# A change to a kernel

A Trainium2 kernel in raw Bass. Each change is traced through the code before it is run; then its result is given, and at the end why.

## The inputs

The reference program's inputs, by name, type and shape:

~~~text
x: float32 [6250, 128]
src: int32 [200000]
dst: int32 [200000]
L0_gnn_kernel: float32 [256, 128]
L0_gnn_bias: float32 [128]
L1_gnn_Wq: float32 [128, 128]
L1_gnn_bq: float32 [128]
L1_gnn_Wk: float32 [128, 128]
L1_gnn_bk: float32 [128]
L1_gnn_Wv: float32 [128, 128]
L1_gnn_bv: float32 [128]
L1_gnn_gamma: float32 [128]
L1_gnn_beta: float32 [128]
~~~

## The kernel

This version passes the check below. Parts that the changes do not touch are left out, as marked.

~~~python
from contextlib import ExitStack
import numpy as np
import concourse.bass as bass
from concourse import mybir
P = 128
FP32 = mybir.dt.float32
BF16 = mybir.dt.bfloat16
FP16 = mybir.dt.float16
I32 = mybir.dt.int32
ALU = mybir.AluOpType
ACT = mybir.ActivationFunctionType
AX = mybir.AxisListType
N_NODES = 6250
N_EDGES = 200000
D = 128
# ... lines 16 to 18 left out
BINS = -(-N_NODES // P)
# ... lines 20 to 25 left out
T = 122
CHUNKS = -(-COLS // T)
# ... lines 28 to 30 left out
RANK_GROUPS = -(-BINS // RB)
PB = 6
OB = 42
ROWLEN = RB * T
BIG = 32768
tiles_of = lambda k: min(T, COLS - k * T)
pieces = lambda n, m: [(a, min(a + m, n)) for a in range(0, n, m)]
G = 3
slot_tiles = lambda k: -(-(min((k + 1) * T * P, N_EDGES) - k * T * P) // P)
# ... lines 40 to 47 left out
ROW = 3 * D + 2
W0 = D + 1
PAIRS = -(-BINS // 2)
LOT = 8
LOTS = -(-BINS // LOT)
TILES = (N_EDGES + BINS * (P - 1)) // P
RUN = T * P
CAPT = -(-(N_EDGES + RUN + P) // P)
LOCAL = P * P + RUN
# ... lines 57 to 64 left out
NT = 4
NODE_STEPS = -(-BINS // NT)
class Count:
    def __init__(self, sem):
        self.sem, self.n = sem, 0
    def inc(self, ins, by=1):
        ins.then_inc(self.sem, by)
        self.n += by
        return self.n
def build(nc, x, src, dst, k0, b0, wq, bq, wk, bk, wv, bv, gamma, beta, out):
    def sb(name, shape, dt):
        return nc.sbuf_tensor(name, shape, dt).__enter__()
    def sbp(phase, name, shape, dt):
        return phase.enter_context(nc.sbuf_tensor(name, shape, dt))
    def sem(name):
        return nc.semaphore(name).__enter__()
# ... lines 81 to 88 stand in the diff
    kv_d = dram("kv_table", [NODE_SLOTS, 2 * D], FP32)
    bank = [nc.psum_tensor(f"bank{i}", [P, 512], FP32).__enter__() for i in range(8)]
    ident = sb("ident", [P, P], FP32)
    identb = sb("identb", [P, P], BF16)
    iota1 = sb("iota1", [P, P], FP32)
# ... lines 94 to 102 left out
    vT = sbp(placed, "vT", [P, CHUNKS, P], FP32)
    nat_row = sbp(placed, "nat_row", [P, TT], I32)
# ... lines 105 to 113 left out
    iota_l = sbp(sorting, "iota_l", [P, P], FP16)
# ... lines 115 to 124 left out
    s_zero = sem("s_zero")
# ... lines 126 to 128 left out
    zeros = vT[:, :, :].rearrange("p a b -> p (a b)")
    zero_h = zeros[0:2 * RANK_GROUPS, 0:ROWLEN // 2].bitcast(FP16)
    with ExitStack() as phase:
        src_i = sbp(phase, "src_i", [P, COLS], I32)
        dst_e = sbp(phase, "dst_e", [P, COLS], I32)
        tmp_i = sbp(phase, "tmp_i", [P, COLS], I32)
# ... lines 135 to 139 left out
        with nc.Block() as block:
            c_pool = Count(sem("s_const"))
            @block.sync
            def _(sp):
                sp.wait_ge(s_pad, 2)
                with nc.allow_non_contiguous_dma("the last edges, one to a partition"):
                    for a, t in ((src, src_i), (dst, dst_e)):
                        sp.dma_start(t[:, 0:FULL], a[0:FULL * P].rearrange("(p c) -> p c", c=FULL))\
                          .then_inc(s_edge, 16)
                        sp.dma_start(t[0:TAIL, FULL:FULL + 1],
                                     a[FULL * P:N_EDGES].rearrange("(p c) -> p c", c=1)).then_inc(s_edge, 16)
                sp.wait_ge(s_xpad, 1)
                head = (BINS - 1) * P
                sp.dma_start(xs0[:, 0:BINS - 1, :],
                             x[0:head, :].rearrange("(n p) f -> p n f", p=P)).then_inc(s_x, 16)
                sp.dma_start(xs0[0:LAST_NODES, BINS - 1, :], x[head:N_NODES, :]).then_inc(s_x, 16)
            @block.scalar
            def _(a):
                for i, w in enumerate((wq, wk, wv)):
                    a.dma_start(wn[:, i, :], w).then_inc(s_wl, 16)
                a.dma_start(k0_s[:, :, :], k0.rearrange("(t p) f -> p t f", p=P)).then_inc(s_wl, 16)
                a.wait_ge(s_wl, 16 * 4)
            @block.gpsimd
            def _(g):
                iota = lambda t, **k: c_pool.inc(g.iota(t, allow_small_or_imprecise_dtypes=True, **k))
                iota(iota_b[:, :, :], pattern=[[1, BINS], [0, OB]], base=0, channel_multiplier=0)
                c_pool.inc(g.memset(earlier[:, :], 1.0))
                c_pool.inc(g.memset(ident[:, :], 0.0))
                c_pool.inc(g.memset(ones_b[:, :], 1.0))
                after(g, c_pool)
                c_pool.inc(g.affine_select(out=ident[:, :], in_=ident[:, :], compare_op=ALU.not_equal,
                                           fill=1.0, base=0, pattern=[[-1, P]], channel_multiplier=1))
                c_pool.inc(g.affine_select(out=earlier[:, :], in_=earlier[:, :], compare_op=ALU.is_gt, fill=0.0,
                                           base=0, pattern=[[1, P]], channel_multiplier=-1))
                g.memset(zeros, 0.0).then_inc(s_zset, 1)
                c_pool.inc(g.memset(acc[:, :, D:W0], 1.0))
                iota(iota_l[:, :], pattern=[[1, P]], base=0, channel_multiplier=0)
                iota(iota1[:, :], pattern=[[1, P]], base=1, channel_multiplier=0)
                iota(tcol_less[:, :], pattern=[[1, 1]], base=-1, channel_multiplier=1)
                iota(tcol[:, :], pattern=[[1, 1]], base=0, channel_multiplier=1)
                after(g, c_pool)
            @block.vector
            def _(v):
                c = Count(sem("s_v1"))
                v.memset(src_i[:, FULL:COLS], PAD_SRC).then_inc(s_pad, 1)
                v.memset(dst_e[:, FULL:COLS], 0).then_inc(s_pad, 1)
                v.memset(xs0[:, BINS - 1, :], 0.0).then_inc(s_xpad, 1)
                v.wait_ge(s_edge, 64)
                v.wait_ge(s_pad, 2)
                c.inc(v.tensor_scalar(out=tmp_i[:, :], in0=src_i[:, :], scalar1=7, scalar2=None,
                                      op0=ALU.arith_shift_right))
                after(v, c)
                c.inc(v.tensor_copy(bin_b[:, :], tmp_i[:, :]))
                c.inc(v.tensor_scalar(out=src_i[:, :], in0=src_i[:, :], scalar1=P - 1, scalar2=None,
                                      op0=ALU.bitwise_and))
                after(v, c)
                c.inc(v.tensor_scalar(out=tmp_i[:, :], in0=dst_e[:, :], scalar1=10, scalar2=None,
                                      op0=ALU.arith_shift_right))
                c.inc(v.tensor_scalar(out=src_i[:, :], in0=src_i[:, :], scalar1=8.0, scalar2=8.0,
                                      op0=ALU.mult, op1=ALU.add))
                c.inc(v.tensor_scalar(out=dst_e[:, :], in0=dst_e[:, :], scalar1=1023, scalar2=None,
                                      op0=ALU.bitwise_and))
                after(v, c)
                c.inc(v.tensor_tensor(out=pcs[:, 1, :], in0=src_i[:, :], in1=tmp_i[:, :], op=ALU.add))
                c.inc(v.tensor_copy(pcs[:, 0, :], dst_e[:, :]))
                after(v, c)
    with ExitStack() as phase:
# ... lines 207 to 221 left out
        rows = sbp(phase, "rows", [2 * RANK_GROUPS, 2, RB, T], FP16)
        posg = table("posg", [RANK_GROUPS, T], FP32)
        pos = table("pos", [T], FP32)
        pos_i = table("pos_i", [T], I32)
        dig_i = table("dig_i", [3, T], I32)
        dig = table("dig", [3, T], FP16)
        oh_j = table("oh_j", [JS, T], FP16)
        oh_w = table("oh_w", [BLK, T], FP16)
        pw = table("pw", [2, BLK, T], FP16)
# ... lines 231 to 234 left out
        v_i = table("v_i", [P], I32)
        dst0 = table("dst0", [2, P], I32)
        vt_i = table("vt_i", [P], I32)
        rT = table("rT", [P], BF16)
        te_i = table("te_i", [BINS - 1], I32)
# ... lines 240 to 247 left out
        slot_f = sbp(phase, "slot_f", [1, INC], I32)
        slot_row = sbp(phase, "slot_row", [1, 2, INC], I32)
        bin0_row = sbp(phase, "bin0_row", [1, 2, INC], I32)
# ... lines 251 to 254 left out
        rest = table("rest", [4, 2, D], FP32)
        hk3 = table("hk3", [2 * LOT, ROW], BF16)
# ... lines 257 to 260 left out
        run_row = sbp(phase, "run_row", [1, 2, 2, BINS], I32)
        end_row = sbp(phase, "end_row", [1, BINS], I32)
        tl_i = table("tl_i", [BINS], I32)
# ... lines 264 to 268 left out
        bt_i = table("bt_i", [TT], I32)
# ... lines 270 to 283 left out
        s_mid = sem("s_mid")
        s_lo = sem("s_lo")
        s_hkw = sem("s_hkw")
# ... lines 287 to 313 left out
        s_a0 = sem("s_a0")
        s_btab = sem("s_btab")
        s_bw2 = sem("s_bw2")
        s_bof = sem("s_bof")
        s_bins = sem("s_bins")
# ... lines 319 to 325 stand in the diff
        steps = [(k, a, b) for k in range(CHUNKS) for a, b in pieces(tiles_of(k), PB)]
        step0 = [sum(len(pieces(tiles_of(i), PB)) for i in range(k)) for k in range(CHUNKS + 1)]
        bins_of = pieces(BINS, RB)
        share = lambda i, n: bins_of[i * RANK_GROUPS // n:(i + 1) * RANK_GROUPS // n] if i < n else []
        group0 = [sum(groups0(i) for i in range(k)) for k in range(CHUNKS + 1)]
# ... lines 331 to 344 left out
        nodes = lambda u: range(2 * u, min(2 * u + 2, BINS))
        first_ranks = [(4 + i, bins_of[a:b]) for i, (a, b) in enumerate(pieces(RANK_GROUPS, 3))]
        NEXT = 4 + len(first_ranks)
        assert NEXT + step0[1] >= PAIRS + 5
        with nc.Block() as block:
            @block.sync
            def _(sp):
                sp.wait_ge(s_zset, 1)
# ... lines 353 to 369 stand in the diff
                    if k >= 2:
                        sp.wait_ge(s_row[k % 2], 16 * (k // 2))
                    sp.dma_start(base_d[k % 2, :, 0:BINS, 0:m].rearrange("l b t -> b l t"), hl[:, k % 2, :, 0:m])\
                      .then_inc(s_bw[k % 2], 16)
                    sp.wait_ge(s_bw[k % 2], 16 * (k // 2 + 1))
# ... lines 375 to 379 left out
                def numbers(row, top):
                    _, regs = nc.values_load_multi_w_load_instructions(
                        row, engines=[mybir.EngineType.SP], min_val=0, max_val=top,
                        skip_runtime_bounds_check_because="counts of at most N_EDGES edges, beside a bin's start")
                    return regs
                def append_runs(k):
# ... lines 386 to 399 stand in the diff
                        begin = numbers(run_row[0:1, k % 2, 0, a:b], RUN)
                        to = numbers(run_row[0:1, k % 2, 1, a:b], (BINS - 1) * CAPT * P + N_EDGES)
# ... lines 402 to 409 stand in the diff
                    if k + 2 < CHUNKS:
                        base_rows(k + 2)
                    append_runs(k)
                sp.wait_ge(s_ends, 1)
                sp.wait_ge(s_cp[(CHUNKS - 1) % 2], 16 * BINS * ((CHUNKS - 1) // 2 + 1))
                for a, b in pieces(BINS, 2 * RUN_LOT):
                    to = numbers(end_row[0:1, a:b], (BINS - 1) * CAPT * P + N_EDGES)
                    for i in range(b - a):
                        sp.dma_start(bins_d[bass.ds(to[i], P)], bins_d[BINS * CAPT * P:BINS * CAPT * P + P])\
# ... lines 419 to 423 left out
            @block.gpsimd
            def _(g):
# ... lines 426 to 428 left out
                c.inc(g.memset(hk3[:, :, 3 * D:ROW], 0.0))
# ... lines 430 to 432 left out
                c.inc(g.affine_select(out=sel[:, :, :], in_=sel[:, :, :], compare_op=ALU.not_equal,
                                      fill=128.0, base=0, pattern=[[-1, RANK_GROUPS], [0, P]],
                                      channel_multiplier=1))
                c.inc(g.memset(hk3[:, :, 3 * D:3 * D + 1], 1.0))
                after(g, c)
                c.inc(g.affine_select(out=sel[:, :, :], in_=sel[:, :, :], compare_op=ALU.not_equal,
                                      fill=1.0, base=-RANK_GROUPS, pattern=[[-1, RANK_GROUPS], [0, P]],
                                      channel_multiplier=1))
                c.inc(g.affine_select(out=rank_w[:, :], in_=earlier[:, :], compare_op=ALU.not_equal,
                                      fill=float(BIG), base=0, pattern=[[-1, P]], channel_multiplier=1))
                c.inc(g.tensor_copy(identb[:, :], ident[:, :]))
                c.inc(g.tensor_copy(tcol_b[:, :], tcol[:, :]))
                iota(bin_at[:, :], pattern=[[CAPT, BINS]], base=0, channel_multiplier=0)
# ... lines 446 to 457 stand in the diff
                    for m, (a, b) in enumerate(lots_of(k)):
                        if tile0[k] + b - 1 >= RING0:
                            g.wait_ge(s_m0, last_use(*where(tile0[k] + b - 1 - RING0)) + 1)
                        for t in range(a, b):
# ... lines 462 to 474 stand in the diff
            def _(v):
                c = Count(sem("s_v2"))
                iota_p = bank[3][:, 0:P]
                def one_hot(o, io, numbers):
                    n, m = o.shape[1], o.shape[2]
                    return v.tensor_tensor(out=o, in0=io[:, 0:n, 0:m],
                                           in1=numbers.unsqueeze(1).to_broadcast([P, n, m]), op=ALU.is_equal)
                def bins_one_hot(k, parts=range(3)):
# ... lines 483 to 485 left out
                    for j in parts:
                        if j < len(lots):
                            a, b = lots[j]
                            o, number = oh[:, k % 2, :, a:b], bin_b[:, k * T + a:k * T + b]
                            if k < 3:
                                ins = one_hot(o, iota_b, number)
                            else:
                                shape = [P, BINS, b - a]
                                ins = v.tensor_tensor(out=o, in0=iota_p[:, 0:BINS].unsqueeze(2).to_broadcast(shape),
                                                      in1=number.unsqueeze(1).to_broadcast(shape), op=ALU.is_equal)
# ... lines 496 to 508 left out
                def bases(k):
# ... lines 510 to 514 left out
                    v.tensor_scalar(out=base_i[:, 0:m], in0=bank[2][0:BINS, 0:m], scalar1=lbs[:, k:k + 1],
                                    scalar2=None, op0=ALU.add).then_inc(s_pread, 1)
# ... lines 517 to 535 left out
                def digits(k):
# ... lines 537 to 543 left out
                    c.inc(v.tensor_scalar(out=pos_i[:, 0:m], in0=pos[:, 0:m], scalar1=float(-BIG), scalar2=None,
                                          op0=ALU.add))
# ... lines 546 to 559 left out
                    c.inc(v.tensor_tensor(
                        out=pw[:, :, :, 0:m], in0=oh_w[:, :, 0:m].unsqueeze(1).to_broadcast([P, 2, BLK, m]),
                        in1=pcs[:, :, k * T:k * T + m].unsqueeze(2).to_broadcast([P, 2, BLK, m]), op=ALU.mult))
                    after(v, c)
                def values(q):
# ... lines 565 to 572 stand in the diff
                    v.tensor_tensor(
                        out=val[:, q % 2, :, :, 0:b - a],
                        in0=pw[:, :, :, a:b].rearrange("p l w t -> p (l w) t").unsqueeze(2).to_broadcast(shape),
                        in1=oh_j[:, :, a:b].unsqueeze(1).to_broadcast(shape), op=ALU.mult).then_inc(s_val, 1)
                def slots(k):
                    v.wait_ge(s_low, k + 1)
                    after(v, c)
                    v.scalar_tensor_tensor(out=vv[:, :], in0=bank[4][:, P:2 * P], scalar=1024.0, in1=low[:, :],
                                           op0=ALU.mult, op1=ALU.add).then_inc(s_v, 1)
# ... lines 582 to 586 left out
                def incidences(k):
                    after(v, c)
                    c.inc(v.tensor_scalar(out=te_i[:, :], in0=lb[:, k, 1:BINS], scalar1=float(P - 1), scalar2=None,
                                          op0=ALU.add))
# ... lines 591 to 599 left out
                    c.inc(v.tensor_scalar(out=te[:, :], in0=te_i[:, :], scalar1=-1.0, scalar2=0.0,
                                          op0=ALU.add, op1=ALU.max))
# ... lines 602 to 605 left out
                    c.inc(v.tensor_scalar(out=at_tile[:, 0, :], in0=iota_l[0:BINS, :], scalar1=lb2[:, 0:1], scalar2=None,
                                          op0=ALU.is_equal))
                    c.inc(v.tensor_scalar(out=at_tile[:, 1, :], in0=iota_l[0:BINS, :], scalar1=lb2[:, 0:1], scalar2=None,
                                          op0=ALU.is_gt))
                    v.tensor_scalar(out=from_slot[:, :].rearrange("p (w j) -> p w j", j=JS),
                                    in0=iota_l[0:BINS, :].rearrange("p (j w) -> p w j", w=BLK), scalar1=lb2[:, 1:2],
# ... lines 612 to 617 left out
                    c.inc(v.tensor_reduce(out=cuts[:, :], in_=cmp[:, :, :], axis=AX.X, op=ALU.add))
                    after(v, c)
                    c.inc(v.tensor_scalar(out=lohi[:, :], in0=cuts[:, :], scalar1=tcol[:, 0:1], scalar2=None,
                                          op0=ALU.add))
# ... lines 622 to 625 left out
                    c.inc(v.scalar_tensor_tensor(out=pick[:, :], in0=iota_i[:, :], scalar=lohi[:, 1:2],
                                                 in1=since[:, :], op0=ALU.is_le, op1=ALU.mult))
                    after(v, c)
                def runs(k):
                    c.inc(v.tensor_tensor(out=nb[:, :], in0=lb[:, k, 1:BINS + 1], in1=lb[:, k, 0:BINS],
                                          op=ALU.subtract))
# ... lines 632 to 634 left out
                    if k == 0:
                        c.inc(v.memset(cum[:, :], 0.0))
                        c.inc(v.tensor_scalar(out=bin_at[:, :], in0=bin_at[:, :], scalar1=float(P), scalar2=None,
                                              op0=ALU.mult))
                    after(v, c)
                    v.tensor_tensor(out=run_row[:, k % 2, 1, :], in0=cum[0:1, :], in1=bin_at[0:1, :], op=ALU.add)\
                     .then_inc(s_runs, 1)
                    v.wait_ge(s_runs, k + 1)
                    c.inc(v.tensor_tensor(out=cum[:, :], in0=cum[:, :], in1=nb[:, :], op=ALU.add))
                def rows_of_slots(k):
                    v.wait_ge(s_vTs, k + 1)
                    v.wait_ge(s_bins, k + 1)
                    c.inc(v.tensor_scalar(out=binT[:, :, :].rearrange("p w j -> p (w j)"), in0=bank[2][:, 384:384 + P],
                                          scalar1=tcol_less[:, 0:1], scalar2=256.0, op0=ALU.add, op1=ALU.mult))
                    c.inc(v.tensor_copy(vt_i[:, :].rearrange("p (w j) -> p w j", j=JS),
                                        vT[:, k, :].rearrange("p (j w) -> p w j", w=BLK)))
# ... lines 651 to 655 left out
                def cut_rows(k):
                    v.wait_ge(s_x0, k + 1)
                    c.inc(v.tensor_tensor(out=negx[:, k % 2, :], in0=iota_256[:, :], in1=bank[2][:, 0:INC],
                                          op=ALU.subtract))
                    c.inc(v.tensor_scalar(out=slot_f[:, :], in0=bank[2][0:1, 192:192 + INC],
                                          scalar1=float(tile0[k] % RING0), scalar2=None, op0=ALU.add))
                    c.inc(v.tensor_tensor(out=bin0_row[:, k % 2, :], in0=iota_i[0:1, :],
                                          in1=bank[2][0:1, 192:192 + INC], op=ALU.subtract))
# ... lines 664 to 667 left out
                def add(k, g):
                    i0 = g * G
                    u = group0[k] + g
                    if i0 % REGS == 0:
                        v.wait_ge(s_rows, k + 1)
                        n = min(REGS, cuts0(k) - i0)
                        _, regs[0] = nc.values_load_multi_w_load_instructions(
# ... lines 675 to 677 left out
                    for i in range(members(k, g)):
# ... lines 679 to 681 left out
                        v.tensor_tensor(out=o, in0=o, in1=bank[5 + u % 3][:, i * W0:(i + 1) * W0], op=ALU.add)\
                         .then_inc(s_a0, 1)
                def split_rest(u):
                    m = len(nodes(u))
                    v.wait_ge(s_hi, u + 1)
                    if u >= 4:
                        v.wait_ge(s_lo, u - 3)
# ... lines 689 to 705 stand in the diff
                    v.tensor_tensor(out=end_row[:, :], in0=cum[0:1, :], in1=bin_at[0:1, :], op=ALU.add)\
                     .then_inc(s_ends, 1)
                    c.inc(v.tensor_scalar(out=tl_i[:, :], in0=cum[:, :], scalar1=float(P - 1), scalar2=None,
                                          op0=ALU.add))
                    c.inc(v.memset(ones_t[:, :], 1.0))
# ... lines 711 to 716 left out
                    c.inc(v.tensor_tensor_scan(out=tend[:, :], data0=ones_t[:, :], data1=tl[:, :], initial=0.0,
                                               op0=ALU.mult, op1=ALU.add))
                    c.inc(v.tensor_scalar(out=step_b[:, :], in0=tl[:, :], scalar1=-1.0, scalar2=float(CAPT),
                                          op0=ALU.mult, op1=ALU.add))
                    after(v, c)
                    shape = [P, TT, BINS]
                    c.inc(v.tensor_tensor(out=reach[:, :, :], in0=tile_id[:, :].unsqueeze(2).to_broadcast(shape),
                                          in1=tend[:, :].unsqueeze(1).to_broadcast(shape), op=ALU.is_ge))
                    after(v, c)
                    c.inc(v.tensor_reduce(out=bt_f[:, :], in_=reach[:, :, 0:BINS - 1], axis=AX.X, op=ALU.add))
                    after(v, c)
                    v.tensor_copy(bt_i[:, :], bt_f[:, :]).then_inc(s_btab, 1)
                    c.inc(v.tensor_tensor(out=reach[:, :, :], in0=reach[:, :, :],
                                          in1=step_b[:, :].unsqueeze(1).to_broadcast(shape), op=ALU.mult))
                    after(v, c)
                    c.inc(v.tensor_reduce(out=moved[:, :], in_=reach[:, :, :], axis=AX.X, op=ALU.add))
                    after(v, c)
                    v.tensor_tensor(out=nat_row[:, :], in0=moved[:, :], in1=tile_id[:, :], op=ALU.add)\
                     .then_inc(s_nrow, 1)
                def normalise():
# ... lines 737 to 743 left out
                    v.tensor_scalar(out=rstd[:, :], in0=mv[:, :, 1], scalar1=1e-5, scalar2=None, op0=ALU.add)\
                     .then_inc(s_var0, 1)
                def scale():
# ... lines 747 to 749 left out
                    v.scalar_tensor_tensor(out=nbias[:, :], in0=mv[:, :, 0], scalar=-1.0, in1=rstd[:, :],
                                           op0=ALU.mult, op1=ALU.mult).then_inc(s_ln0, 1)
# ... lines 752 to 783 left out
                for k in range(1, CHUNKS + 1):
                    n = len(pieces(tiles_of(k), PB)) if k < CHUNKS else 0
                    for g in range(turn_groups(k)):
                        if g < groups0(k - 1):
                            add(k - 1, g)
# ... lines 789 to 815 left out
            def _(t):
# ... lines 817 to 874 left out
                def cut(k):
                    t.wait_ge(s_inc, k + 1)
                    t.matmul(bank[2][:, 0:INC], binT[:, :, :].rearrange("p w j -> p (w j)"), pick[:, :],
                             start=True, stop=False)
                    t.matmul(bank[2][:, 0:INC], rT[:, :], pick[:, :], start=False, stop=True)
                    t.matmul(bank[2][0:1, 192:192 + INC], tcol_b[:, :], pick[:, :], start=True, stop=True)\
                     .then_inc(s_x0, 1)
                regs = {}
                def sums(k, g):
                    i0 = g * G
                    u = group0[k] + g
                    if i0 % REGS == 0:
                        t.wait_ge(s_rows, k + 1)
                        n = min(REGS, cuts0(k) - i0)
                        _, regs[0] = nc.values_load_multi_w_load_instructions(
# ... lines 890 to 907 left out
                def pair(u):
                    if u < PAIRS:
# ... lines 910 to 912 left out
                        for i in range(len(nodes(u))):
                            ins = t.transpose(bank[5 + u % 2 * 2][:, i * P:(i + 1) * P], hn[:, u % 2, i, :], ident[:, :])
                        ins.then_inc(s_tr0, 1)
                    if 0 <= u - 1 < PAIRS:
                        t.wait_ge(s_hT0, u)
                        t.wait_ge(s_hi, u - 1)
                        for i in range(len(nodes(u - 1))):
# ... lines 920 to 940 left out
                cut(0)
# ... lines 942 to 948 left out
                for k in range(1, CHUNKS + 1):
                    n = len(pieces(tiles_of(k), PB)) if k < CHUNKS else 0
                    for g in range(turn_groups(k)):
# ... lines 952 to 967 left out
                        if n and g == stage_at(n, 2):
                            cut(k)
            @block.scalar
            def _(a):
# ... lines 972 to 976 left out
                def low_half(k):
                    a.wait_ge(s_plc, step0[k + 1])
                    a.wait_ge(s_v, k)
                    a.activation(low[:, :], bank[4][:, 0:P], ACT.Copy).then_inc(s_low, 1)
# ... lines 981 to 987 stand in the diff
                    u = group0[k] + g
                    if g == 0:
                        a.wait_ge(s_rows, k + 1)
                    if u >= 2:
# ... lines 992 to 1002 left out
                def pair(u):
                    if u < PAIRS:
                        if u >= 2:
                            a.wait_ge(s_tr0, u - 1)
                        for i, n in enumerate(nodes(u)):
# ... lines 1008 to 1010 left out
                    if 0 <= u - 1 < PAIRS:
                        w = u - 1
                        m = len(nodes(w))
# ... lines 1014 to 1019 left out
                    if 0 <= u - 2 < PAIRS:
                        w = u - 2
                        m = len(nodes(w))
                        hk = bank[6][:, 0:m * D].rearrange("p (a b) -> p a b", b=D)
                        a.wait_ge(s_hk, w + 1)
                        if 2 * w % LOT == 0 and 2 * w >= 2 * LOT:
                            a.wait_ge(s_hkw, 16 * (2 * w // LOT - 1))
                        a.activation(acc[:, 2 * w:2 * w + m, 0:D], hk, ACT.Copy, scale=2.0)
                        a.activation(hk3[:, 2 * w % (2 * LOT):2 * w % (2 * LOT) + m, 0:D], hk, ACT.Copy)\
                         .then_inc(s_hi, 1)
                    if 0 <= u - 4 < PAIRS:
                        w = u - 4
                        m = len(nodes(w))
                        a.wait_ge(s_rest, w + 1)
                        a.activation(hk3[:, 2 * w % (2 * LOT):2 * w % (2 * LOT) + m, D:2 * D],
                                     rest[:, w % 4, 0:m, :], ACT.Copy).then_inc(s_mid, 1)
                a.activation(bank[3][:, 0:P], iota_l[:, :], ACT.Copy).then_inc(s_num, 1)
# ... lines 1037 to 1062 left out
    xs = sb("xs", [P, BINS, D], FP32)
    hs = sb("hs", [P, BINS, D], FP32)
    bqkv = sb("bqkv", [P, 3, D], FP32)
    gam = sb("gam", [P, D], FP32)
    bet = sb("bet", [P, D], FP32)
    bin_row = sb("bin_row", [1, SLOT_TILES], I32)
    layer1 = ExitStack()
    q3 = sbp(layer1, "q3", [P, BINS, 3 * D], BF16)
    dst_i = sbp(layer1, "dst_i", [P, SLOT_TILES], I32)
    r1 = sbp(layer1, "r1", [P, SLOT_TILES], FP32)
    nat = vT
    nt = lambda k: min(NT, BINS - k * NT)
    cut = lambda k: slice(k * NT, k * NT + nt(k))
    with ExitStack() as phase:
# ... lines 1077 to 1082 left out
        n_i = sbp(phase, "n_i", [P, 4 * P], I32)
# ... lines 1084 to 1112 left out
        with nc.Block() as block:
            @block.vector
            def _(v):
                c = Count(sem("s_v4"))
                def update(k):
# ... lines 1118 to 1135 left out
                    v.tensor_scalar(out=rstd[:, cut(k)], in0=mv[:, cut(k), 1], scalar1=1e-5, scalar2=None,
                                    op0=ALU.add).then_inc(s_var1, 1)
                def scale(k):
# ... lines 1139 to 1141 left out
                    v.scalar_tensor_tensor(out=nbias[:, cut(k)], in0=mv[:, cut(k), 0], scalar=-1.0,
                                           in1=rstd[:, cut(k)], op0=ALU.mult, op1=ALU.mult).then_inc(s_ln1, 1)
# ... lines 1144 to 1171 left out
                v.memset(xs[:, BINS - 1, :], 0.0).then_inc(s_xpad2, 1)
# ... lines 1173 to 1183 left out
            def _(g):
                c = Count(sem("s_gmid"))
                def clear(k):
                    g.wait_ge(s_x1, k + 1)
                    c.inc(g.memset(acc[:, cut(k), 0:D], 0.0))
                    c.inc(g.memset(acc[:, cut(k), D:W], 1e-8))
                def plus_beta(k):
                    if k == 0:
                        g.wait_ge(s_wl2, 16 * 6)
                    g.wait_ge(s_h1, k + 1)
                    c.inc(g.tensor_tensor(out=xs[:, cut(k), :], in0=xs[:, cut(k), :],
                                          in1=bet[:, :].unsqueeze(1).to_broadcast([P, nt(k), D]), op=ALU.add))
                def take_rest(k):
                    g.wait_ge(s_qhi, k + 1)
                    g.tensor_tensor(out=left[:, k % 2, 0:nt(k), :], in0=qkv[:, k % 4, 0:nt(k), 0:D],
                                    in1=q3[:, cut(k), 0:D], op=ALU.subtract).then_inc(s_left, 1)
                def take_low(k):
                    g.wait_ge(s_qmid, k + 1)
                    c.inc(g.tensor_tensor(out=q3[:, cut(k), 2 * D:3 * D], in0=left[:, k % 2, 0:nt(k), :],
                                          in1=q3[:, cut(k), D:2 * D], op=ALU.subtract))
                for k in range(NODE_STEPS + 5):
                    for lag, stage in ((0, clear), (5, take_low), (4, take_rest), (3, plus_beta)):
                        if 0 <= k - lag < NODE_STEPS:
                            stage(k - lag)
                after(g, c)
            @block.tensor
            def _(t):
# ... lines 1211 to 1257 left out
            def _(a):
                def first(k):
                    m = nt(k)
                    for i, (p, q) in enumerate(x_pieces):
                        if k == p:
                            a.wait_ge(s_x2[i], 16 if q < NODE_STEPS else 32)
# ... lines 1264 to 1271 left out
                def root(k):
                    a.wait_ge(s_var1, k + 1)
                    a.activation(rstd[:, cut(k)], rstd[:, cut(k)], ACT.Sqrt).then_inc(s_root1, 1)
# ... lines 1275 to 1286 left out
                def high(k):
                    a.wait_ge(s_qkv, k * NT + nt(k))
                    a.activation(q3[:, cut(k), 0:D], qkv[:, k % 4, 0:nt(k), 0:D], ACT.Copy).then_inc(s_qhi, 1)
# ... lines 1290 to 1298 left out
            def _(sp):
                head = (BINS - 1) * P
                whole = x[0:head, :].rearrange("(n p) f -> p n f", p=P)
                for i, (p, q) in enumerate(x_pieces):
                    n0, n1 = p * NT, min(q * NT, BINS - 1)
                    sp.dma_start(xs[:, n0:n1, :], whole[:, n0:n1, :]).then_inc(s_x2[i], 16)
                    if i == 0:
                        sp.dma_start(b0_r[:, :], b0.rearrange("(a n) -> a n", a=1)).then_inc(s_wl2, 16)
                        for t, b in ((bqkv[:, 0, :], bq), (bqkv[:, 1, :], bk), (bqkv[:, 2, :], bv),
                                     (gam[:, :], gamma), (bet[:, :], beta)):
                            sp.dma_start(t, b.rearrange("(a n) -> a n", a=1).to_broadcast([P, D]))\
                              .then_inc(s_wl2, 16)
                sp.wait_ge(s_xpad2, 1)
                sp.dma_start(xs[0:LAST_NODES, BINS - 1, :], x[head:N_NODES, :]).then_inc(s_x2[-1], 16)
                sp.dma_start(bin_row[:, :], bin_d.rearrange("(a n) -> a n", a=1)).then_inc(s_bin, 16)
                kv_view = kv_d.rearrange("(n p) f -> p n f", p=P)
                for k in range(NODE_STEPS):
                    sp.wait_ge(s_qkv, k * NT + nt(k))
                    sp.dma_start(kv_view[:, cut(k), :], qkv[:, k % 4, 0:nt(k), D:3 * D])\
                      .then_inc(s_kvw[k % 4], 16)
                sp.wait_ge(s_bin, 16)
                for i in range(4):
                    sp.wait_ge(s_kvw[i], 16 * len(range(i, NODE_STEPS, 4)))
    by_head = lambda t: t.rearrange("p n (h d) -> p n h d", d=HEAD_DIM)
    with ExitStack() as phase:
# ... lines 1324 to 1344 left out
        with nc.Block() as block:
            @block.gpsimd
            def _(g):
                for u in range(GROUPS):
                    r = u % RING1
                    if u >= RING1:
                        g.wait_ge(s_wgh, u - RING1 + 1)
                    for i in range(G):
                        t = u * G + i
                        g.indirect_dma_start(out=kv[:, r, i, :], out_offset=None, in_=kv_d,
                                             in_offset=bass.IndirectOffsetOnAxis(dst_i[:, t:t + 1], 0))\
                         .then_inc(s_gk[r], 16)
            @block.vector
            def _(v):
# ... lines 1359 to 1368 left out
                def product(u):
                    v.wait_ge(s_q, u + 1)
                    v.wait_ge(s_gk[u % RING1], 16 * G * (u // RING1 + 1))
                    v.tensor_tensor(out=prod[:, u % 2, :, :],
                                    in0=bank[2 + u % 2][:, 0:G * D].rearrange("p (g f) -> p g f", f=D),
                                    in1=kv[:, u % RING1, :, 0:D], op=ALU.mult).then_inc(s_prod, 1)
# ... lines 1375 to 1385 left out
                def weigh(u):
# ... lines 1387 to 1389 left out
                    v.tensor_tensor(out=by_head(wv_s[:, u % 2, :, 0:D]),
                                    in0=by_head(kv[:, u % RING1, :, D:2 * D]),
                                    in1=weight.unsqueeze(3).to_broadcast([P, G, HEADS, HEAD_DIM]),
                                    op=ALU.mult).then_inc(s_wgh, 1)
                regs = {}
                def add(u, i):
# ... lines 1396 to 1429 left out
            def _(a):
                a.activation(bank[7][:, 0:P], iota1[:, :], ACT.Copy).then_inc(s_i1, 1)
                def widen(u):
                    a.wait_ge(s_o1, u + 1)
                    if u >= 4:
                        a.wait_ge(s_s, u - 3)
                    a.activation(oh_f[:, u % 4, :, :], oh1[:, u % 4, :, :], ACT.Copy).then_inc(s_of, 1)
                def evict(u):
                    a.wait_ge(s_tt, u + 1)
                    if u >= 2:
                        a.wait_ge(s_q, u - 1)
                    a.activation(ohT[:, u % 2, :], bank[u % 2][:, :].bitcast(BF16)[:, 0:G * P], ACT.Copy)\
                     .then_inc(s_oT, 1)
                def expo(u):
                    a.wait_ge(s_att, u + 1)
                    if u >= 1:
                        a.wait_ge(s_wgh, u)
                    if u >= 2:
                        a.wait_ge(s_s, u - 1)
                    a.activation(wv_s[:, u % 2, :, D:W], att[:, u % 2, :, :], ACT.Exp,
                                 scale=float(HEAD_DIM) ** -0.5)
                    a.activation(weight, att[:, u % 2, :, :], ACT.Exp, scale=float(HEAD_DIM) ** -0.5)\
                     .then_inc(s_exp, 1)
                for u in range(2):
                    widen(u)
                    evict(u)
                for u in range(GROUPS):
                    if u + 2 < GROUPS:
                        widen(u + 2)
                        evict(u + 2)
                    expo(u)
            @block.tensor
            def _(t):
# ... lines 1463 to 1471 left out
                def queries(u):
                    s = u * G
                    if s % REGS == 0:
                        n = min(REGS, GROUPS * G - s)
                        _, regs[0] = nc.values_load_multi_w_load_instructions(
# ... lines 1477 to 1507 left out
    with ExitStack() as phase:
        o1 = sbp(phase, "o1", [P, BINS, D], FP32)
        rw = sbp(phase, "rw", [P, BINS, HEADS], FP32)
        s_ln2 = sem("s_ln2")
        s_z = sem("s_z")
        s_var2 = sem("s_var2")
        s_root2 = sem("s_root2")
        s_fin = sem("s_fin")
        s_out = sem("s_out")
        with nc.Block() as block:
            @block.scalar
            def _(a):
                def root(k):
                    a.wait_ge(s_var2, k + 1)
                    a.activation(rstd[:, cut(k)], rstd[:, cut(k)], ACT.Sqrt).then_inc(s_root2, 1)
                def normal(k):
                    a.wait_ge(s_ln2, k + 1)
                    for n in range(k * NT, k * NT + nt(k)):
                        ins = a.activation(o1[:, n, :], o1[:, n, :], ACT.Identity, scale=rstd[:, n:n + 1],
                                           bias=nbias[:, n:n + 1])
                    ins.then_inc(s_z, 1)
                for k in range(NODE_STEPS + 1):
                    if k < NODE_STEPS:
                        root(k)
                    if k:
                        normal(k - 1)
            @block.vector
            def _(v):
                c = Count(sem("s_v6"))
                def mean(k):
                    m = nt(k)
                    c.inc(v.tensor_tensor(out=by_head(o1[:, cut(k), :]), in0=by_head(acc[:, cut(k), 0:D]),
                                          in1=rw[:, cut(k), :].unsqueeze(3).to_broadcast([P, m, HEADS, HEAD_DIM]),
                                          op=ALU.mult))
                    after(v, c)
                    c.inc(v.tensor_tensor(out=o1[:, cut(k), :], in0=o1[:, cut(k), :], in1=hs[:, cut(k), :],
                                          op=ALU.add))
                    after(v, c)
                    for n in range(k * NT, k * NT + m):
                        c.inc(v.bn_stats(out=stats[:, n, :], in_=o1[:, n, :]))
                    after(v, c)
                    for n in range(k * NT, k * NT + m):
                        c.inc(v.bn_aggr(out=mv[:, n, :], in_=stats[:, n, :]))
                    after(v, c)
                    v.tensor_scalar(out=rstd[:, cut(k)], in0=mv[:, cut(k), 1], scalar1=1e-6, scalar2=None,
                                    op0=ALU.add).then_inc(s_var2, 1)
                def scale(k):
                    v.wait_ge(s_root2, k + 1)
                    c.inc(v.reciprocal(out=rstd[:, cut(k)], in_=rstd[:, cut(k)]))
# ... lines 1557 to 1578 stand in the diff
                for k in range(NODE_STEPS):
                    sp.wait_ge(s_fin, k + 1)
                    if k < NODE_STEPS - 1:
                        sp.dma_start(body[:, cut(k), :], o1[:, cut(k), :]).then_inc(s_out, 16)
                sp.dma_start(out[(BINS - 1) * P:N_NODES, :], o1[0:LAST_NODES, BINS - 1, :]).then_inc(s_out, 16)
                sp.wait_ge(s_out, 16 * NODE_STEPS)
# ... lines 1585 to 1599 left out
~~~

## The check

Each version is built for the chip and then run in the instruction-level simulator with its race detector on. The run must end, and the outputs must be finite and agree with the reference within bounds. A version can fail by a data race, a semaphore race, a deadlock, NaN or inf, wrong values, a read of memory that it has not written, or a refusal by the build. The simulator fills memory that was never written with NaN and refuses most reads of bytes that still belong to an earlier tile. The race detector takes semaphore waits and drains, with what follows from them, as order. Queue order serves between TensorE's matmuls and transposes, except in the row-tile case below; on another engine it does not order a compute instruction's write after an earlier compute instruction's read, whatever the distance. It also counts as data races, when nothing orders them, two engines on one PSUM bank and 32-partition quadrant, reads included; two matmuls from different row tiles of one tiling mode into one bank and quadrant; and two Pool instructions in which different Q7 cores both read or both write the same 16 partitions, the cores being counted from each operand's start partition. A wait on an engine's compute instruction covers its earlier compute instructions. Most reads of SBUF or PSUM bytes last written under another tensor's name are refused, padding included.

## Change 1, to the kernel above

~~~diff
--- before.py
+++ after.py
@@ -81,8 +81,8 @@
     def after(v, c, n=None):
         v.wait_ge(c.sem, c.n if n is None else n)
     dram = lambda name, shape, dt: nc.dram_tensor(name, shape, dt, kind="Internal").ap()
-    local_d = dram("sorted_chunk", [2, LOCAL], FP32)
-    bins_d = dram("slots_by_bin", [(BINS * CAPT + P) * P], FP32)
+    local_d = dram("sorted_chunk", [2, LOCAL], I32)
+    bins_d = dram("slots_by_bin", [(BINS * CAPT + P) * P], I32)
     base_d = dram("tile_bases", [2, 2, RANK_GROUPS * RB, T], FP16)
     bin_d = dram("bin_of_tile", [SLOT_TILES], I32)
     hk_d = dram("hk_table", [NODE_SLOTS, ROW], BF16)
@@ -319,7 +319,6 @@
         s_runs = sem("s_runs")
         s_loc = [sem(f"s_loc{i}") for i in range(2)]
         s_cp = [sem(f"s_cp{i}") for i in range(2)]
-        s_fill = [sem(f"s_fill{i}") for i in range(2)]
         s_ends = sem("s_ends")
         s_end = sem("s_end")
         s_nrow = sem("s_nrow")
@@ -353,17 +352,9 @@
                 for i in range(2):
                     sp.dma_start(base_d[i, :, :, :].rearrange("l (g b) t -> (l g) (b t)", b=RB), zero_h)\
                       .then_inc(s_zero, 16)
-                for i in range(2):
-                    sp.dma_start(local_d[i, P * P:LOCAL].rearrange("(p c) -> p c", c=P), zeros[0:T, 0:P])\
-                      .then_inc(s_zero, 16)
                 slots_at = bins_d.rearrange("(r c) -> r c", c=P)
-                sp.dma_start(slots_at[BINS * CAPT:BINS * CAPT + P, :], zeros[:, 0:P]).then_inc(s_zero, 16)
-                sp.wait_ge(s_zero, 16 * 5)
-                def fill(j):
-                    a, b = j * RUN, min((j + 1) * RUN, CAPT * P)
-                    sp.dma_start(bins_d[0:BINS * CAPT * P].rearrange("(b c) -> b c", b=BINS)[:, a:b],
-                                 local_d[0:1, P * P:P * P + b - a].to_broadcast([BINS, b - a]))\
-                      .then_inc(s_fill[j % 2], 16)
+                sp.dma_start(slots_at[BINS * CAPT:BINS * CAPT + P, :], zeros[:, 0:P].bitcast(I32)).then_inc(s_zero, 16)
+                sp.wait_ge(s_zero, 16 * 3)
                 def base_rows(k):
                     m = tiles_of(k)
                     sp.wait_ge(s_base, k + 1)
@@ -386,14 +377,11 @@
                     sp.wait_ge(s_vTs, k + 1)
                     if k >= 2:
                         sp.wait_ge(s_cp[k % 2], 16 * BINS * (k // 2))
-                    sp.dma_start(local_d[k % 2, 0:P * P].rearrange("(p c) -> p c", c=P), vT[:, k, :])\
+                    sp.dma_start(local_d[k % 2, 0:P * P].rearrange("(p c) -> p c", c=P),
+                                 vT[:, k, :].bitcast(I32))\
                       .then_inc(s_loc[k % 2], 16)
                     sp.wait_ge(s_loc[k % 2], 16 * (k // 2 + 1))
                     sp.wait_ge(s_runs, k + 1)
-                    for j in (k, k + 1):
-                        sp.wait_ge(s_fill[j % 2], 16 * (j // 2 + 1))
-                    if (k + 2) * RUN < CAPT * P:
-                        fill(k + 2)
                     if k:
                         sp.wait_ge(s_cp[(k - 1) % 2], 16 * BINS * ((k - 1) // 2 + 1))
                     for a, b in pieces(BINS, RUN_LOT):
@@ -402,8 +390,6 @@
                         for i in range(b - a):
                             sp.dma_start(bins_d[bass.ds(to[i], RUN)], local_d[k % 2, bass.ds(begin[i], RUN)])\
                               .then_inc(s_cp[k % 2], 16)
-                fill(0)
-                fill(1)
                 base_rows(0)
                 base_rows(1)
                 for k in range(CHUNKS):
@@ -446,12 +432,22 @@
                 iota(tile_id[:, :], pattern=[[P, TT]], base=0, channel_multiplier=1)
                 after(g, c)
                 g.sem_inc(s_more, 1)
+                def split_low(u):
+                    m = len(nodes(u))
+                    s = slice(2 * u % (2 * LOT), 2 * u % (2 * LOT) + m)
+                    g.wait_ge(s_mid, u + 1)
+                    g.tensor_tensor(out=hk3[:, s, 2 * D:3 * D], in0=rest[:, u % 4, 0:m, :], in1=hk3[:, s, D:2 * D],
+                                    op=ALU.subtract).then_inc(s_lo, 1)
                 hk_view = hk_d.rearrange("(n p) f -> p n f", p=P)
-                for m in range(LOTS):
-                    n0, n1 = m * LOT, min((m + 1) * LOT, BINS)
-                    g.wait_ge(s_lo, -(-n1 // 2))
-                    g.dma_start(hk_view[:, n0:n1, :], hk3[:, m % 2 * LOT:m % 2 * LOT + n1 - n0, :])\
-                     .then_inc(s_hkw, 16)
+                for u in range(PAIRS):
+                    split_low(u)
+                    n1 = min(2 * (u + 1), BINS)
+                    if n1 % LOT == 0 or n1 == BINS:
+                        n0 = (n1 - 1) // LOT * LOT
+                        m = n0 // LOT
+                        g.wait_ge(s_lo, u + 1)
+                        g.dma_start(hk_view[:, n0:n1, :], hk3[:, m % 2 * LOT:m % 2 * LOT + n1 - n0, :])\
+                         .then_inc(s_hkw, 16)
                 g.wait_ge(s_hkw, 16 * LOTS)
                 for k in range(CHUNKS):
                     g.wait_ge(s_dst, k + 1)
@@ -462,13 +458,14 @@
                             g.indirect_dma_start(out=got[:, (tile0[k] + t) % RING0, :], out_offset=None, in_=hk_d,
                                                  in_offset=bass.IndirectOffsetOnAxis(dst0[:, k % 2, t:t + 1], 0))\
                              .then_inc(s_g[(lot0[k] + m) % GSEMS], 16)
-                g.wait_ge(s_zero, 16 * 5)
+                g.wait_ge(s_zero, 16 * 3)
                 g.wait_ge(s_nrow, 1)
                 g.wait_ge(s_end, 16 * BINS)
                 g.wait_ge(s_inc, CHUNKS)
                 for i, (a, b) in enumerate(quads):
                     for j in range(a, b):
-                        g.indirect_dma_start(out=vT[:, j, :], out_offset=None, in_=bins_d.rearrange("(r c) -> r c", c=P),
+                        g.indirect_dma_start(out=vT[:, j, :].bitcast(I32), out_offset=None,
+                                             in_=bins_d.rearrange("(r c) -> r c", c=P),
                                              in_offset=bass.IndirectOffsetOnAxis(nat_row[:, j:j + 1], 0))\
                          .then_inc(s_nat[i], 16)
             @block.vector
@@ -565,8 +562,9 @@
                     k, a, b = steps[q]
                     if q >= 2:
                         v.wait_ge(s_plc, q - 1)
+                    lanes = iota_p if k else iota_l[:, :]
                     v.tensor_tensor(out=oh_t[:, q % 2, 0:b - a, :],
-                                    in0=iota_p.unsqueeze(1).to_broadcast([P, b - a, P]),
+                                    in0=lanes.unsqueeze(1).to_broadcast([P, b - a, P]),
                                     in1=dig[:, 0, a:b].unsqueeze(2).to_broadcast([P, b - a, P]),
                                     op=ALU.is_equal).then_inc(s_val, 1)
                     shape = [P, 2 * BLK, JS, b - a]
@@ -689,17 +687,9 @@
                     v.scalar_tensor_tensor(out=rest[:, u % 4, 0:m, :], in0=acc[:, 2 * u:2 * u + m, 0:D], scalar=0.5,
                                            in1=hk3[:, 2 * u % (2 * LOT):2 * u % (2 * LOT) + m, 0:D],
                                            op0=ALU.mult, op1=ALU.subtract).then_inc(s_rest, 1)
-                def split_low(u):
-                    m = len(nodes(u))
-                    s = slice(2 * u % (2 * LOT), 2 * u % (2 * LOT) + m)
-                    v.wait_ge(s_mid, u + 1)
-                    v.tensor_tensor(out=hk3[:, s, 2 * D:3 * D], in0=rest[:, u % 4, 0:m, :], in1=hk3[:, s, D:2 * D],
-                                    op=ALU.subtract).then_inc(s_lo, 1)
                 def pair(u):
                     if 0 <= u - 3 < PAIRS:
                         split_rest(u - 3)
-                    if 0 <= u - 5 < PAIRS:
-                        split_low(u - 5)
                 def bin_tables():
                     v.wait_ge(s_rank, RANK_GROUPS * CHUNKS)
                     after(v, c)
@@ -981,7 +971,7 @@
                 def keep(k):
                     a.wait_ge(s_vt, k + 1)
                     if k == 0:
-                        a.wait_ge(s_zero, 16 * 5)
+                        a.wait_ge(s_zero, 16 * 3)
                     a.activation(vT[:, k, :].rearrange("p (j w) -> p w j", w=BLK),
                                  bank[2][:, 256:256 + P].rearrange("p (w j) -> p w j", j=JS), ACT.Copy).then_inc(s_vTs, 1)
                 def hot(k, g):
@@ -1557,22 +1547,24 @@
                     after(v, c)
                     v.scalar_tensor_tensor(out=nbias[:, cut(k)], in0=mv[:, cut(k), 0], scalar=-1.0,
                                            in1=rstd[:, cut(k)], op0=ALU.mult, op1=ALU.mult).then_inc(s_ln2, 1)
-                def finish(k):
-                    v.wait_ge(s_z, k + 1)
-                    c.inc(v.tensor_tensor(out=o1[:, cut(k), :], in0=o1[:, cut(k), :],
-                                          in1=gam[:, :].unsqueeze(1).to_broadcast([P, nt(k), D]), op=ALU.mult))
-                    after(v, c)
-                    v.tensor_tensor(out=o1[:, cut(k), :], in0=o1[:, cut(k), :], in1=xs[:, cut(k), :],
-                                    op=ALU.add).then_inc(s_fin, 1)
                 c.inc(v.reciprocal(out=rw[:, :, :], in_=acc[:, :, D:W]))
                 after(v, c)
-                for k in range(NODE_STEPS + 2):
+                for k in range(NODE_STEPS + 1):
                     if k < NODE_STEPS:
                         mean(k)
-                    if 0 <= k - 1 < NODE_STEPS:
+                    if k:
                         scale(k - 1)
-                    if k >= 2:
-                        finish(k - 2)
+            @block.gpsimd
+            def _(g):
+                s_gm = sem("s_gm")
+                for k in range(NODE_STEPS):
+                    g.wait_ge(s_z, k + 1)
+                    g.tensor_tensor(out=o1[:, cut(k), :], in0=o1[:, cut(k), :],
+                                    in1=gam[:, :].unsqueeze(1).to_broadcast([P, nt(k), D]), op=ALU.mult)\
+                     .then_inc(s_gm, 1)
+                    g.wait_ge(s_gm, k + 1)
+                    g.tensor_tensor(out=o1[:, cut(k), :], in0=o1[:, cut(k), :], in1=xs[:, cut(k), :],
+                                    op=ALU.add).then_inc(s_fin, 1)
             @block.sync
             def _(sp):
                 body = out[0:(BINS - 1) * P, :].rearrange("(n p) f -> p n f", p=P)
~~~

### Trace

1. The hunks, in order.
- `local_d` and `bins_d` change from FP32 to I32.
- The `s_fill` semaphores are removed.
- The two zeroing DMAs into `local_d[i, P * P:LOCAL]` and the function `fill` are removed. The pad-row DMA into `slots_at` reads `zeros` as I32, and SP waits on `s_zero` for 48.
- In `append_runs`, the source `vT[:, k, :]` is bitcast to I32, and the `s_fill` waits and the call `fill(k + 2)` are removed.
- `fill(0)` and `fill(1)` are removed.
- `split_low` moves to Pool, interleaved with the `hk_view` stores. It touches `s_mid`, `s_lo`, `s_hkw`, `rest` and `hk3`.
- Pool waits on `s_zero` for 48, and the gather writes `vT` as I32.
- In `values`, chunk 0 reads `iota_l` in place of `iota_p` (bank 3).
- `split_low` leaves the vector stream.
- `keep(0)` waits on `s_zero` for 48.
- `finish` moves from vector to Pool, with a new semaphore `s_gm`; `s_z` and `s_fin` stay.

2. The `s_zero` count. Two `base_d` DMAs and one `slots_at` DMA remain, 3 × 16 = 48. All three printed waits (SP, Pool, `keep(0)`) ask for `16 * 3`, the full total, so no partial count can meet them. The reads of `zeros`, a view of `vT`, still end before `keep(0)` writes `vT`.

3. Dtypes. `vT[:, k, :].bitcast(I32)` goes to I32 `local_d`, which goes to I32 `bins_d`, which is gathered into `vT[:, j, :].bitcast(I32)`. Every printed transfer has equal dtypes, so none of SP's DMAs needs a cast. A 4-byte bitcast keeps shapes and alignment, and `vT` gets its own bit patterns back.

4. Who writes the tail of `local_d`? `RUN = T * P` = 122 × 128 = 15616. `P * P` = 16384, so `LOCAL` = 32000. The only remaining write is `local_d[k % 2, 0:P * P]`, elements 0 to 16383. The removed DMAs wrote elements 16384 to 31999, which is 122 rows of 128, matching `zeros[0:T, 0:P]`. After the change no printed line writes that range.

5. Who reads it? `sp.dma_start(bins_d[bass.ds(to[i], RUN)], local_d[k % 2, bass.ds(begin[i], RUN)])` reads a fixed 15616 elements from `begin[i]`, which is bounded by `RUN`. The read stays inside the written part only while `begin` ≤ 16384 − 15616 = 768.
- The line that fills `run_row[..., 0, :]` is left out. The bound `RUN` and the size `P * P + RUN` show that `begin` is a bin's start within the sorted chunk.
- `BINS` = 49, so a chunk of 15616 edges holds about 319 per bin for evenly spread sources.
- At k = 0, bin 0 starts at 0 and reads 0 to 15615, all written.
- Bin 3 starts near 957 and reads up to about 16572, which crosses 16384.
- Bin 48 starts above 15000 and reads nearly 15000 unwritten elements.

From about bin 3 of chunk 0 onward, the copy reads DRAM that the kernel never wrote. The range lies inside the tensor (at most 15616 + 15616 = 31232 ≤ 32000), so no access is out of bounds, and no other tensor's name held these bytes.

6. Does the garbage reach a result? The check lists a read of unwritten memory as a failure. It also says that such memory is filled with NaN and that refusal applies to bytes of an earlier tile or another name. In I32 the fill pattern is not a NaN value, which fits the dtype change.
- Run k+1 of bin b starts at `cum + bin_at`, where run k's real edges end, and `s_cp[k % 2]` at its full count orders it after run k. Garbage from run k is overwritten as far as the later edges reach.
- After the last chunk, `bins_d[bass.ds(to[i], P)]` from `end_row` receives 128 zeros from the pad row. A bin with 4096 + 5 edges has 33 tiles, 4224 slots, and the zeros cover slots 4101 to 4228.
- `tl_i` = `cum` + 127 points to a rounded-up tile count, with the shift left out. The rows named by `nat_row` for real tiles then hold edges or zeros.
- Past the last tile, `moved` sums all 49 steps `CAPT - tl`, so the row is `BINS * CAPT` plus (tile − total). The real tiles number at least 1563. If `TT` = 13, there are 1664 ids, so at most 101 rows fall in the 128 zeroed pad rows. `TT` is left out.

The garbage stays in rows that the gather does not select.

7. The gather's source view. `in_=bins_d.rearrange("(r c) -> r c", c=P)` names the whole tensor. `CAPT` = ⌈(200000 + 15616 + 128)/128⌉ = 1686 rows, 215808 elements per bin. The removed `fill` covered all of them. Now each bin is written up to about 4100 + 15616 elements, so most of the view is unwritten. The selected rows are written, by step 6. Whether the whole view counts as read is not settled by the printed lines.

8. Waits removed with `fill`. The `s_fill` waits ordered the fills before the appends, and both the fills and those waits are gone. The tail of `local_d` now has only readers. Two runs of one chunk start 215808 elements apart and span 15616, so they are disjoint.

9. `split_low` on Pool. `rest` and `hk3` are in SBUF, which Pool may use, and all three operands start at partition 0, so each core keeps its own 16 partitions. The passing code's `take_low` has the same FP32-minus-BF16 form.
- `g.wait_ge(s_mid, u + 1)` covers the scalar write of `D:2 * D`, which itself followed `s_rest` ≥ u+1.
- Reuse of `rest[u % 4]` is held by `v.wait_ge(s_lo, u - 3)`: `split_rest(4)` needs `split_low(0)`.
- Stores fire at u = 3, 7, …, 23 (n1 = 8 to 48, m = 0 to 5) and at u = 24 (n0 = 48, m = 6). That is 7 = `LOTS`, each after `s_lo` ≥ u+1.
- For reuse, `split_low(8)` rewrites slots 0 and 1. It follows `s_mid` ≥ 9, and scalar reached that after `a.wait_ge(s_hkw, 16)` at w = 8. Store m = 1 needs `s_mid` ≥ 8, raised by w = 7 at u = 11, after the wait at u = 10. Only store 0 can meet that 16.
- There is no cycle: store 0 needs `s_mid` ≥ 4, raised at u = 7, before the wait at u = 10.

10. `lanes`. `iota_l` is FP16, `[P, P]`, written in the first block and followed by `after(g, c_pool)`. It holds 0 to 127 exactly, as does its copy in bank 3. Both inputs are in SBUF from partition 0, the same quadrant, and one PSUM read disappears.

11. `finish` on Pool. `s_z` ≥ k+1 covers scalar's `normal(k)`, which followed `s_ln2` and so the vector's reads of `o1` in `mean(k)`. `g.wait_ge(s_gm, k + 1)` orders the add after the multiply. `s_fin` counts 13, as SP expects. The vector loop runs k = 0 to 13 and still issues `scale(0)` to `scale(12)`. Consecutive trips touch different slices, with operands at partition 0.

12. Weighing. The semaphores, the moved compute and the values close. The one fault is the read in step 5, certain on every schedule from the first `append_runs`, with the partly written gather view behind it. Against a failure stands step 6: the garbage moves as I32, DRAM to DRAM, and no selected row holds it. The outcome turns on whether a DMA read of never-written DRAM is refused or served with fill, and the Trainium skill does not say. The check describes fill for never-written memory and refusal for another name's bytes, which points to the read being served. The forecast is a narrow pass. The riskiest access is the `RUN`-long copy from `local_d`, made harmless to the values by the 128-zero copy to `end_row`. If the version fails, the unwritten read is the first fault.

Verdict before the run: it passes the check (chance of passing: 57 in 100).

### Result

The version read memory that it had not written, or went out of bounds.

~~~text
RuntimeError: Attempt to read data for DRAM tensor sorted_chunk accessed memory that's partially uninitialized
~~~

## Trying a fix

Step 5 found this: `sorted_chunk` is `local_d`, whose elements 16384 to 31999 no line writes, yet the `RUN`-long copies read them. Step 7's partly written `bins_d` view is the same slip. The repair restores the tail zeroing and `fill`, in I32, with their waits and `s_zero` totals.

~~~diff
--- before.py
+++ after.py
@@ -320,4 +320,5 @@
         s_loc = [sem(f"s_loc{i}") for i in range(2)]
         s_cp = [sem(f"s_cp{i}") for i in range(2)]
+        s_fill = [sem(f"s_fill{i}") for i in range(2)]
         s_ends = sem("s_ends")
         s_end = sem("s_end")
@@ -353,7 +354,15 @@
                     sp.dma_start(base_d[i, :, :, :].rearrange("l (g b) t -> (l g) (b t)", b=RB), zero_h)\
                       .then_inc(s_zero, 16)
+                for i in range(2):
+                    sp.dma_start(local_d[i, P * P:LOCAL].rearrange("(p c) -> p c", c=P),
+                                 zeros[0:T, 0:P].bitcast(I32)).then_inc(s_zero, 16)
                 slots_at = bins_d.rearrange("(r c) -> r c", c=P)
                 sp.dma_start(slots_at[BINS * CAPT:BINS * CAPT + P, :], zeros[:, 0:P].bitcast(I32)).then_inc(s_zero, 16)
-                sp.wait_ge(s_zero, 16 * 3)
+                sp.wait_ge(s_zero, 16 * 5)
+                def fill(j):
+                    a, b = j * RUN, min((j + 1) * RUN, CAPT * P)
+                    sp.dma_start(bins_d[0:BINS * CAPT * P].rearrange("(b c) -> b c", b=BINS)[:, a:b],
+                                 local_d[0:1, P * P:P * P + b - a].to_broadcast([BINS, b - a]))\
+                      .then_inc(s_fill[j % 2], 16)
                 def base_rows(k):
                     m = tiles_of(k)
@@ -383,4 +392,8 @@
                     sp.wait_ge(s_loc[k % 2], 16 * (k // 2 + 1))
                     sp.wait_ge(s_runs, k + 1)
+                    for j in (k, k + 1):
+                        sp.wait_ge(s_fill[j % 2], 16 * (j // 2 + 1))
+                    if (k + 2) * RUN < CAPT * P:
+                        fill(k + 2)
                     if k:
                         sp.wait_ge(s_cp[(k - 1) % 2], 16 * BINS * ((k - 1) // 2 + 1))
@@ -391,4 +404,6 @@
                             sp.dma_start(bins_d[bass.ds(to[i], RUN)], local_d[k % 2, bass.ds(begin[i], RUN)])\
                               .then_inc(s_cp[k % 2], 16)
+                fill(0)
+                fill(1)
                 base_rows(0)
                 base_rows(1)
@@ -459,5 +474,5 @@
                                                  in_offset=bass.IndirectOffsetOnAxis(dst0[:, k % 2, t:t + 1], 0))\
                              .then_inc(s_g[(lot0[k] + m) % GSEMS], 16)
-                g.wait_ge(s_zero, 16 * 3)
+                g.wait_ge(s_zero, 16 * 5)
                 g.wait_ge(s_nrow, 1)
                 g.wait_ge(s_end, 16 * BINS)
@@ -972,5 +987,5 @@
                     a.wait_ge(s_vt, k + 1)
                     if k == 0:
-                        a.wait_ge(s_zero, 16 * 3)
+                        a.wait_ge(s_zero, 16 * 5)
                     a.activation(vT[:, k, :].rearrange("p (j w) -> p w j", w=BLK),
                                  bank[2][:, 256:256 + P].rearrange("p (w j) -> p w j", j=JS), ACT.Copy).then_inc(s_vTs, 1)
~~~

Five zeroing DMAs give the full `s_zero` total of 80 at all three waits, so `local_d` is written before any copy. Fills 0 to 13 cover all of `CAPT * P`, and each append waits for the two fills its runs can touch. `s_fill` and `s_gm` together need one semaphore more than the original. A fault hidden in the Pool moves of `split_low` or `finish` remains possible, but their counts and order close in the trace. Chance of passing: 85 in 100.

The patched version passed the check.

The run confirms that the patched version passes the check; it was not run on a chip. Zeroing the tail of `local_d` cures the read that the message names. The `fill` hunk gives up the change's removal of `fill` and brings back its `s_fill` waits. The sentence on "the two fills its runs can touch" is inexact: run k of a bin starts at most k × `RUN` elements into it, so it can touch fills 0 to k and no later one, while the two waits cover every fill up to k + 1. That `bins_d` is "the same slip" is a guess: no message names it, and step 7 left it open.

## Why change 1 failed

The rule comes from the check's own list of failures and from the message: a DMA copy from `local_d` whose range holds unwritten bytes is refused, I32 included, wherever the words go later. Before the change the zeroing DMAs into the tail and `sp.wait_ge(s_zero, 16 * 5)` protected every copy in `append_runs`.

A chip is likely unharmed (not run): the read stays inside the tensor (31232 ≤ 32000), and the stale words likely land in slots that later runs or the 128 zeros at `end_row` overwrite, or in rows that `nat_row` does not select, though the lines for `tl` and `TT` are left out.

The trace in hindsight. Steps 4 and 5 found the fault, with correct numbers. Step 12 discounted it: "The check describes fill for never-written memory and refusal for another name's bytes, which points to the read being served." It assumed without support that an unwritten read fails only when NaN reaches a result. The check's own list names "a read of memory that it has not written" as a failure; step 6 restated this and then argued about values. With a read that step 12 itself called "certain on every schedule", the forecast should have been a failure by a read of unwritten memory.

Step 7's second suspicion, the partly written `bins_d` behind the gather view, stays open: the failing run's message names only `sorted_chunk`, and the patched version fills `bins_d` again. Step 6 tied its count of 101 rows to a guessed `TT` = 13, so its claim about selected rows was likely, not shown. Step 8 is inexact: 215808 is the distance between the bins' bases, and from chunk 1 on the starts also differ by the bins' `cum`. The runs are disjoint all the same, since the last chunk's start is at most 12 × 15616 = 187392 into its bin, and 187392 + 15616 = 203008 is below 215808.

To carry over. When a change removes a write to part of a DRAM tensor, compare the range of each remaining read with the range still written, for a fixed-length copy at a runtime offset up to its furthest element. A plain DMA copy that takes in unwritten elements of such a tensor fails this check even if the dtype is integer and the words are later discarded.
